# A change to a kernel

A Trainium2 kernel in Tile. Each change is traced through the code before it is run; then its result is given, and at the end why.

## The inputs

From the reference program:

~~~python
kernel_name = 'mk_recurrent_d2_jaxref_r8_8e7c6c'
~~~

The reference program's inputs, by name, type and shape:

~~~text
L0_attn_x: float32 [1, 2048, 128]
L0_attn_Wq: float32 [128, 128]
L0_attn_bq: float32 [128]
L0_attn_Wk: float32 [128, 128]
L0_attn_bk: float32 [128]
L0_attn_Wv: float32 [128, 128]
L0_attn_bv: float32 [128]
L0_ffn_Wqkv: float32 [384, 128]
L0_ffn_bqkv: float32 [384]
L0_ffn_Wo: float32 [128, 128]
L0_ffn_bo: float32 [128]
L0_ffn_g1: float32 [128]
L0_ffn_be1: float32 [128]
L0_ffn_g2: float32 [128]
L0_ffn_be2: float32 [128]
L0_ffn_Wg: float32 [8, 128]
L0_ffn_W1: float32 [8, 128, 512]
L0_ffn_b1: float32 [8, 512]
L0_ffn_W2: float32 [8, 512, 128]
L0_ffn_b2: float32 [8, 128]
L1_attn_W_qkv: float32 [128, 384]
L1_attn_W_out: float32 [128, 128]
L1_ffn_g1: float32 [128]
L1_ffn_g2: float32 [128]
L1_ffn_Wq: float32 [128, 128]
L1_ffn_Wkc: float32 [32, 128]
L1_ffn_Wvc: float32 [32, 128]
L1_ffn_Wo: float32 [128, 128]
L1_ffn_Wr: float32 [8, 128]
L1_ffn_expert_bias: float32 [8]
L1_ffn_sW1: float32 [128, 128]
L1_ffn_sW2: float32 [128, 128]
L1_ffn_sW3: float32 [128, 128]
L1_ffn_eW1: float32 [8, 128, 128]
L1_ffn_eW2: float32 [8, 128, 128]
L1_ffn_eW3: float32 [8, 128, 128]
~~~

## The kernel

This version passes the check below. Parts that the changes do not touch are left out, as marked.

~~~python
import math
from contextlib import ExitStack
import numpy as np
import concourse.bass as bass
import concourse.tile as tile
from concourse import mybir
from concourse.masks import make_identity
from concourse._compat import with_exitstack
F32 = mybir.dt.float32
F32R = mybir.dt.float32r
I32 = mybir.dt.int32
U8 = mybir.dt.uint8
AF = mybir.ActivationFunctionType
ALU = mybir.AluOpType
AX = mybir.AxisListType
PSUM = bass.MemoryType.PSUM
P = 128
T = 2048
NT = T // P
G = 4
NG = NT // G
GW = G * P
E = 8
FC = 4
H0 = 4
DK = P // H0
H1 = 16
HD = P // H1
CS = 64
NC = T // CS
GC = GW // CS
KR = 3 * DK + 2
NS = NT + E - 1
SLOTS = NS * P
WROW = 2 * FC * P + FC + P
WAHEAD = 3
NEG = -1.0e38
PACKS = {
# ... lines 39 to 45 left out
ROWS = [("bo", P), ("g1", P), ("be1", P), ("g2", P), ("be2", P), ("bv", P)]
@with_exitstack
def two_layers(ctx: ExitStack, tc: tile.TileContext, a: dict, out: bass.AP):
    nc = tc.nc
    consts = ctx.enter_context(tc.tile_pool(name="consts", bufs=1))
    weights = ctx.enter_context(tc.tile_pool(name="weights", bufs=1))
    keep = ctx.enter_context(tc.tile_pool(name="keep", bufs=1))
    small = ctx.enter_context(tc.tile_pool(name="small", bufs=4))
    dram = ctx.enter_context(tc.tile_pool(name="dram", bufs=1, space=bass.MemoryType.DRAM))
    ps_av = ctx.enter_context(tc.tile_pool(name="ps_av", bufs=1, space=PSUM))
    ps_ck = ctx.enter_context(tc.tile_pool(name="ps_ck", bufs=6, space=PSUM))
    xs = keep.tile([P, NT, P], F32, tag="xs", name="xs")
    x_in = a["x"].rearrange("(n p) d -> p n d", p=P)
    def load_x(g):
        sl = slice(g * G, (g + 1) * G)
        nc.sync.dma_start(xs[:, sl, :], x_in[:, sl, :])
    c0s, l0s = ExitStack(), ExitStack()
    c0 = c0s.enter_context(tc.tile_pool(name="c0", bufs=1))
    l0 = l0s.enter_context(tc.tile_pool(name="l0", bufs=1, side="right"))
    def pack(name, eng, pool):
        parts = PACKS[name]
        t = pool.tile([P, sum(w for _, w in parts)], F32, tag=name, name=name)
        eng.dma_start(t, a[name])
        lo = 0
        out = {}
        for part, w in parts:
            out[part] = t[:, lo : lo + w]
            lo += w
        return out
# ... lines 75 to 77 left out
    rows_t = c0.tile([P, sum(w for _, w in ROWS)], F32, tag="rows", name="rows")
    nc.scalar.dma_start(rows_t, a["rows"].partition_broadcast(P))
    rows, lo = {}, 0
# ... lines 81 to 86 left out
    ident = consts.tile([P, P], F32, tag="ident", name="ident")
    make_identity(nc, ident)
    causal = consts.tile([P, P], F32, tag="causal", name="causal")
# ... lines 90 to 94 left out
    before_t = consts.tile([P, P], F32, tag="before_t", name="before_t")
# ... lines 96 to 100 left out
    ones_t = consts.tile([P, P], F32, tag="ones_t", name="ones_t")
    nc.vector.memset(ones_t, 1.0)
    rev = consts.tile([P, E], F32, tag="rev", name="rev")
    for e in range(E):
        nc.gpsimd.memset(rev[:, e : e + 1], float(E - e))
    part_i = consts.tile([P, 1], I32, tag="part_i", name="part_i")
    part_f = consts.tile([P, 1], F32, tag="part_f", name="part_f")
    nc.gpsimd.iota(part_i, pattern=[[0, 1]], base=0, channel_multiplier=1)
    nc.vector.tensor_copy(part_f, part_i)
    first_i = consts.tile([P, NS], I32, tag="first_i", name="first_i")
    first_f = consts.tile([P, NS], F32, tag="first_f", name="first_f")
    nc.gpsimd.iota(first_i, pattern=[[P, NS]], base=0, channel_multiplier=0)
    nc.vector.tensor_copy(first_f, first_i)
    def evac(i, dst, src):
        if i % 2 == 0:
            nc.vector.tensor_copy(dst, src)
        else:
            nc.scalar.copy(dst, src)
    def moments(src, tiles, name):
        mv = small.tile([P, len(tiles), 2], F32, tag="mv", name=f"mv_{name}", bufs=6)
        for i, n in enumerate(tiles):
            st = small.tile([P, 6], F32, tag="st", name=f"st_{name}_{n}")
            nc.vector.bn_stats(st, src[:, n, :P])
            nc.vector.bn_aggr(mv[:, i, :], st)
        return mv
    def rsqrt(ve, name):
        shape = [P, ve.shape[1]]
        vh = small.tile(shape, F32, tag="rs_vh", name=f"vh_{name}")
        t = small.tile(shape, F32, tag="rs_t", name=f"t_{name}")
        r = small.tile(shape, F32, tag="rs_r", name=f"r_{name}", bufs=6)
# ... lines 131 to 134 left out
        for _ in range(3):
# ... lines 136 to 139 left out
    def factors(src, tiles, eps, name):
        mv = moments(src, tiles, name)
        ve = small.tile([P, len(tiles)], F32, tag="rs_ve", name=f"ve_{name}")
        nc.vector.tensor_scalar(ve, mv[:, :, 1], eps, None, ALU.add)
        r = rsqrt(ve, name)
        mr = small.tile([P, len(tiles)], F32, tag="mr", name=f"mr_{name}", bufs=6)
        nc.vector.scalar_tensor_tensor(mr, mv[:, :, 0], -1.0, r, ALU.mult, ALU.mult)
        return r, mr
    def scale_shift(dst, src, r, mr):
        nc.gpsimd.tensor_scalar(dst, src, r, mr, ALU.mult, ALU.add)
    def bank(name, pool=None, tag="ck"):
        return (pool or ps_ck).tile([P, GW], F32, tag=tag, name=name)
    def scale_shift_by(i, dst, src, r, mr):
        if i % 2 == 0:
            scale_shift(dst, src, r, mr)
        else:
            nc.scalar.activation(dst, src, AF.Identity, bias=mr, scale=r)
    def by_tile(ps):
        return ps.rearrange("p (j d) -> p j d", j=G)
    def transposed(src, g, name):
        tp = bank(f"tp_{name}_{g}")
        for j in range(G):
            nc.tensor.transpose(tp[:, j * P : (j + 1) * P], src[:, g * G + j, :P], ident)
        return tp
    def spread(row, shape=(P, G, P)):
        return row.unsqueeze(1).to_broadcast(list(shape))
    def first_of_largest(v, pool, name, nt=NT):
        mx = pool.tile([P, nt], F32, tag=f"fl_mx{nt}", name=f"flm_{name}", bufs=2)
        oh = pool.tile([P, nt, E], F32, tag=f"fl_oh{nt}", name=f"flo_{name}", bufs=2)
        cm = pool.tile([P, nt], F32, tag=f"fl_cm{nt}", name=f"flc_{name}", bufs=2)
        whole = [P, nt, E]
        nc.vector.tensor_reduce(mx, v, AX.X, ALU.max)
        nc.vector.tensor_tensor(oh, v, mx.unsqueeze(2).to_broadcast(whole), ALU.is_equal)
        nc.vector.tensor_tensor(oh, oh, rev.unsqueeze(1).to_broadcast(whole), ALU.mult)
        nc.vector.tensor_reduce(cm, oh, AX.X, ALU.max)
        nc.vector.tensor_tensor(oh, oh, cm.unsqueeze(2).to_broadcast(whole), ALU.is_equal)
        return mx, oh
    def gate_stream(z, s, g, th):
        sl = slice(g * G, (g + 1) * G)
        nc.scalar.activation(th, z[:, sl, :], AF.Tanh, scale=0.5)
        nc.vector.scalar_tensor_tensor(th, th, 1.0, z[:, sl, :], ALU.add, ALU.mult)
        nc.vector.scalar_tensor_tensor(th, th, 0.5, s[:, sl, :], ALU.mult, ALU.mult)
        nc.gpsimd.tensor_tensor(xs[:, sl, :], xs[:, sl, :], th, ALU.add)
    wf = l0.tile([P, P], F32, tag="wf", name="wf")
    bf = l0.tile([P, P], F32, tag="bf", name="bf")
# ... lines 185 to 192 left out
    bq_s = l0.tile([P, 1], F32, tag="bq_s", name="bq_s")
    nc.vector.tensor_scalar(bq_s, wa0["bq"], 1.0 / math.sqrt(P), None, ALU.mult)
    xn = l0.tile([P, NT, P], F32, tag="xn", name="xn0")
    xnT = l0.tile([P, T], F32, tag="xnT", name="xnT0")
    y = c0.tile([P, NT, P + 1], F32, tag="y", name="y0")
    yT = l0.tile([P, T], F32, tag="yT", name="yT0")
    lg = l0.tile([P, NT, E], F32, tag="lg", name="lg0")
    qT = c0.tile([P, T], F32, tag="qT", name="qT0")
    kT = c0.tile([P, T], F32, tag="kT", name="kT0")
    val = c0.tile([P, NT, P + 1], F32, tag="val", name="val0")
    s0 = c0.tile([P, NT, P], F32, tag="s0", name="s0")
# ... lines 204 to 207 left out
    def f_x(lo, hi):
        tiles = list(range(lo, hi))
        r, mr = factors(xs, tiles, 1e-5, f"x0_{lo}")
        for i, n in enumerate(tiles):
            scale_shift_by(n, xn[:, n, :], xs[:, n, :], r[:, i : i + 1], mr[:, i : i + 1])
# ... lines 213 to 227 left out
    def f_yT(g):
        cols = slice(g * GW, (g + 1) * GW)
        nc.scalar.activation(
            yT[:, cols], transposed(y, g, "y0"), AF.Identity, bias=wg0["be1"], scale=wg0["g1"]
        )
    def f_lg(g):
        ps = bank(f"lg0_{g}")
        for j in range(G):
            n = g * G + j
            nc.tensor.matmul(
                ps[:, j * E : (j + 1) * E], lhsT=yT[:, n * P : (n + 1) * P], rhs=wg0["wgT"],
                start=True, stop=True,
            )
        nc.vector.tensor_copy(
            lg[:, g * G : (g + 1) * G, :], ps[:, : G * E].rearrange("p (j e) -> p j e", j=G)
        )
# ... lines 244 to 265 left out
    sorted_in = dram.tile([SLOTS, P + 1], F32, tag="sorted_in", name="sorted_in")
    moe_d = dram.tile([T + SLOTS, P], F32, tag="moe_d", name="moe_d")
    slots = sorted_in.rearrange("(n p) d -> p n d", p=P)
    for lo, hi in ((0, 12), (12, NS)):
        blank = c0.tile([P, 12, P + 1], F32, tag="probs", name=f"blank{lo}", bufs=2)
# ... lines 271 to 276 left out
    _, sel = first_of_largest(lg, l0, "g0")
# ... lines 278 to 284 left out
    cum = l0.tile([P, E * NT + 1], F32, tag="cum", name="cum")
# ... lines 286 to 291 left out
    room = small.tile([P, E], F32, tag="room", name="room")
# ... lines 293 to 296 left out
    ends = small.tile([P, E], F32, tag="ends", name="ends")
    nc.vector.tensor_tensor_scan(ends, ones_t[:, :E], room, 0.0, ALU.mult, ALU.add)
    shift = small.tile([P, E], F32, tag="shift", name="shift")
    nc.vector.tensor_tensor(shift, ends, room, ALU.subtract)
    nc.vector.tensor_tensor(shift, shift, lo_e, ALU.subtract)
    whole = [P, NT, E]
    place = l0.tile(whole, F32, tag="place", name="place")
# ... lines 304 to 309 left out
    slot = l0.tile([P, NT], I32, tag="slot", name="slot")
    slot_f = small.tile([P, NT], F32, tag="slot_f", name="slot_f")
    nc.vector.tensor_reduce(slot_f, place, AX.X, ALU.add)
    nc.vector.tensor_copy(slot, slot_f)
    def apart(ins, group):
        tc.declare_no_dep(ins.ins, group=group, reason="each writes rows of its own")
        tc.add_to_no_dep_group(group, ins.ins)
# ... lines 317 to 325 left out
    owner = l0.tile([P, NS, E], F32, tag="owner", name="owner")
# ... lines 327 to 330 left out
    owned = small.tile([P, NS], F32, tag="owned", name="owned")
    nc.vector.tensor_reduce(owned, owner, AX.X, ALU.add)
    nc.vector.tensor_scalar(owned, owned, float(E - 1), float(P), ALU.min, ALU.mult)
    wrow = l0.tile([P, NS], I32, tag="wrow", name="wrow")
# ... lines 335 to 337 left out
    def causal_scores(n):
# ... lines 339 to 341 left out
        mx = small.tile([P, NG], F32, tag="mx", name=f"mx{n}")
        pr = c0.tile([P, T], F32, tag="probs", name=f"probs{n}", bufs=2)
        held = []
        for i, (lo, hi) in enumerate(parts):
# ... lines 346 to 355 left out
        if len(parts) > 1:
            neg = small.tile([P, 1], F32, tag="neg", name=f"neg{n}")
            nc.vector.tensor_reduce(neg, mx[:, : len(parts)], AX.X, ALU.max, negate=True)
        for lo, hi, s in held:
            nc.scalar.activation(pr[:, lo:hi], s[:, : hi - lo], AF.Exp, bias=neg)
        return pr
    def causal_close(n, pr):
        nk = n + 1
        po = bank(f"av{n}", ps_av, ("av2", "to2")[n % 2])
        blocks = [list(range(lo, min(lo + G, nk))) for lo in range(0, nk, G)]
        def turn(i):
            tp = bank(f"pt{n}_{i}")
            for j, k in enumerate(blocks[i]):
                nc.tensor.transpose(
                    tp[:, j * P : (j + 1) * P], pr[:, k * P : (k + 1) * P], ident
                )
            pt = c0.tile([P, GW], F32, tag="pt", name=f"pts{n}_{i}", bufs=3)
            w = len(blocks[i]) * P
            evac(1 if n >= NT - 5 else i + 1, pt[:, :w], tp[:, :w])
            return pt
# ... lines 376 to 386 left out
        rec = small.tile([P, 1], F32, tag="rec", name=f"rec{n}")
# ... lines 388 to 391 left out
    def causal_rows():
        before = None
        for n in range(NT):
            pr = causal_scores(n)
            yield
            if before is not None:
                yield from causal_close(*before)
                closed.append(before[0])
            before = (n, pr)
        yield from causal_close(*before)
        closed.append(before[0])
    closed = []
    def turns(gen, n):
        for _ in range(n):
            if next(gen, "end") == "end":
                break
    wts, xts, ids, hts = {}, {}, {}, {}
    def expert_weights(t):
        w = l0.tile([P, WROW], F32, tag="wt", name=f"wt{t}", bufs=WAHEAD + 1)
        nc.gpsimd.indirect_dma_start(
            out=w, out_offset=None, in_=a["f0_experts"],
            in_offset=bass.IndirectOffsetOnAxis(ap=wrow[:, t : t + 1], axis=0),
        )
        wts[t] = w
    def expert_rows(t):
        k = min(G, NS - t)
        xr = l0.tile([P, G, P + 1], F32, tag="xr", name=f"xr{t}", bufs=3)
        nc.sync.dma_start(
            xr[:, :k, :],
            sorted_in[t * P : (t + k) * P, :].rearrange("(n p) d -> p n d", p=P),
        )
        return xr, k
    def expert_turn(t, xr, k):
        tp = bank(f"xt{t}")
        for j in range(k):
            nc.tensor.transpose(tp[:, j * P : (j + 1) * P], xr[:, j, :P], ident)
        xt = l0.tile([P, GW], F32, tag="xt", name=f"xts{t}", bufs=2)
        nc.vector.tensor_scalar(
            xt[:, : k * P], tp[:, : k * P], wg0["g1"], wg0["be1"], ALU.mult, ALU.add
        )
        for j in range(k):
            xts[t + j] = xt[:, j * P : (j + 1) * P]
            ids[t + j] = xr[:, j, P : P + 1].bitcast(I32)
    def expert_first(t):
        w = wts[t]
        ps = bank(f"eh{t}")
        ht = l0.tile([P, FC, P], F32, tag="ht", name=f"ht{t}", bufs=2)
# ... lines 439 to 443 left out
        for f in range(FC):
            bias = w[:, 2 * FC * P + f : 2 * FC * P + f + 1]
            if f % 2 == 0:
                nc.scalar.activation(ht[:, f, :], ps[:, f * P : (f + 1) * P], AF.Relu, bias=bias)
            else:
                nc.vector.tensor_scalar(
                    ht[:, f, :], ps[:, f * P : (f + 1) * P], bias, 0.0, ALU.add, ALU.max
                )
        hts[t] = ht
    def expert_second(t):
# ... lines 454 to 460 left out
        o = l0.tile([P, P], F32, tag="eo", name=f"eos{t}", bufs=4)
        nc.vector.tensor_tensor(o, ps[:, :P], w[:, 2 * FC * P + FC :], ALU.add)
        apart(
            nc.gpsimd.indirect_dma_start(
                out=moe_d[:, :], out_offset=bass.IndirectOffsetOnAxis(ap=ids.pop(t), axis=0),
                in_=o, in_offset=None,
            ),
            "scatter_out",
# ... lines 469 to 472 left out
    rowsx = expert_rows(0)
    turns(ca, 12)
    for t in range(NS + 1):
        if t < NS:
# ... lines 477 to 485 left out
        if t % 2 == 0:
            turns(ca, 1)
    l0s.close()
    moe = c0.tile([P, NT, P], F32, tag="moe", name="moe")
    for g in range(NG):
        sl = slice(g * G, (g + 1) * G)
        nc.vector.tensor_tensor(y[:, sl, :P], y[:, sl, :P], spread(rows["g1"]), ALU.mult)
        nc.vector.tensor_tensor(y[:, sl, :P], y[:, sl, :P], spread(rows["be1"]), ALU.add)
    for g in range(NG):
        nc.sync.dma_start(
            moe[:, g * G : (g + 1) * G, :],
            moe_d[g * GW : (g + 1) * GW, :].rearrange("(n p) d -> p n d", p=P),
        )
    zr = {}
    def z_stats(i):
        for g in (2 * i, 2 * i + 1):
            sl = slice(g * G, (g + 1) * G)
            nc.gpsimd.tensor_tensor(moe[:, sl, :], moe[:, sl, :], y[:, sl, :P], ALU.add)
        tiles = list(range(i * NT // 2, (i + 1) * NT // 2))
        r, mr = factors(moe, tiles, 1e-5, f"z0_{i}")
        for k, n in enumerate(tiles):
            zr[n] = (r[:, k : k + 1], mr[:, k : k + 1])
    def z_group(g):
        sl = slice(g * G, (g + 1) * G)
        for n in range(g * G, (g + 1) * G):
            scale_shift_by(n, moe[:, n, :], moe[:, n, :], *zr.pop(n))
        nc.vector.tensor_tensor(moe[:, sl, :], moe[:, sl, :], spread(rows["g2"]), ALU.mult)
        nc.gpsimd.tensor_tensor(moe[:, sl, :], moe[:, sl, :], spread(rows["be2"]), ALU.add)
        th = c0.tile([P, G, P], F32, tag="th", name=f"th0_{g}", bufs=2)
        gate_stream(moe, s0, g, th)
# ... lines 516 to 518 left out
    f1_g1, f1_g2, f1_wrT = wl1["g1"], wl1["g2"], wl1["wrT"]
    xn = keep.tile([P, NT, P], F32, tag="xn1", name="xn1")
    s1 = keep.tile([P, NT, P], F32, tag="s1", name="s1")
    comb_d = dram.tile([NG, E, GW], F32, tag="comb_d", name="comb_d")
    parts_d = dram.tile([NG, 2, P, GW], F32, tag="parts_d", name="parts_d")
    r1 = ctx.enter_context(tc.tile_pool(name="r1", bufs=1, side="right", reuse_waits="tile"))
    a1s = ExitStack()
    a1 = a1s.enter_context(tc.tile_pool(name="a1", bufs=1, side="right", reuse_waits="tile"))
    def row(name, dtype=F32):
        return r1.tile([P, GW], dtype, tag="row", name=name, bufs=11)
    def flip(dst, src, name, scale=None, i=0):
        tp = bank(f"tp_{name}")
        for j in range(G):
            nc.tensor.transpose(tp[:, j * P : (j + 1) * P], src[:, j, :], ident)
        if scale is not None:
            nc.vector.tensor_scalar(dst, tp, scale, None, ALU.mult)
        else:
            evac(i, dst, tp)
    def onto_tokens(ps, lhs, w, width):
        for j in range(G):
            nc.tensor.matmul(
                ps[:, j * width : (j + 1) * width], lhsT=lhs[:, j * P : (j + 1) * P], rhs=w,
                start=True, stop=True,
            )
        return ps[:, : G * width].rearrange("p (j w) -> p j w", j=G)
    xnT, nx2T, nxT = {}, {}, {}
    qs = {0: r1.tile([KR, H0, GW], F32R, tag="qs0", name="qs0")}
    ks = r1.tile([KR, T], F32R, tag="ks", name="ks")
    nc.gpsimd.memset(ks[3 * DK :, :].bitcast(F32), 1.0)
    val2 = r1.tile([P, NT, DK], F32, tag="val", name="val2")
    ones = ones_t[:, :DK]
    def load_queries(g):
        for i, j in enumerate((0, 0, 1)):
            nc.sync.dma_start(
                qs[g][i * DK : (i + 1) * DK, :, :].bitcast(F32),
                parts_d[g, j].rearrange("(h k) t -> k h t", h=H0),
            )
    xr1 = {}
    def front_stats(gs):
        n = len(gs) * G
        mv = moments(xs, list(range(gs[0] * G, (gs[-1] + 1) * G)), f"x1_{gs[0]}")
        ve = small.tile([P, 2 * n], F32, tag="rs_ve", name=f"ve_x1_{gs[0]}")
        nc.vector.tensor_scalar(ve[:, :n], mv[:, :, 1], 1e-5, None, ALU.add)
        nc.vector.tensor_scalar(ve[:, n:], mv[:, :, 1], 1.0 + 1e-6, 1e-11, ALU.mult, ALU.add)
        r = rsqrt(ve, f"x1_{gs[0]}").rearrange("p (i j) -> p i j", i=2)
        mr = small.tile([P, 2, n], F32, tag="mr8", name=f"mr_x1_{gs[0]}", bufs=2)
        nc.vector.scalar_tensor_tensor(
            mr, mv[:, :, 0].unsqueeze(1).to_broadcast([P, 2, n]), -1.0, r, ALU.mult, ALU.mult
        )
        for k in range(n):
# ... lines 569 to 571 left out
    def front(g):
        cols = slice(g * GW, (g + 1) * GW)
        tiles = slice(g * G, (g + 1) * G)
        nx = row(f"nx_{g}").rearrange("p (j d) -> p j d", j=G)
        for j in range(G):
            scale_shift_by(j, nx[:, j, :], xs[:, g * G + j, :], *xr1[g * G + j][1])
        yield
        nxT = row(f"nxT_{g}")
        flip(nxT, nx, f"nx_{g}", scale=f1_g1)
        ps = bank(f"k2_{g}")
        nc.tensor.matmul(ps[: 3 * DK, :], lhsT=f1_wkc, rhs=nxT, start=True, stop=True)
        nc.scalar.copy(ks[: 3 * DK, cols], ps[: 3 * DK, :])
        low = slice(DK, 2 * DK)
        nc.vector.tensor_tensor(ks[low, cols], ps[low, :], ks[low, cols].bitcast(F32), ALU.subtract)
        yield
        ps = bank(f"q2_{g}")
        nc.tensor.matmul(ps, lhsT=f1_wqT, rhs=nxT, start=True, stop=True)
        scale = 1.0 / math.sqrt(DK)
        qh, ql = row(f"qh_{g}", F32R), row(f"ql_{g}", F32R)
        nc.scalar.mul(qh, ps, scale)
        nc.vector.scalar_tensor_tensor(ql, ps, scale, qh.bitcast(F32), ALU.mult, ALU.subtract)
        for i, t in enumerate((qh, ql)):
            nc.sync.dma_start(parts_d[g, i], t.bitcast(F32))
        if g == 0:
            load_queries(0)
        yield
        nc.scalar.copy(val2[:, tiles, :], onto_tokens(bank(f"v2_{g}"), nxT, f1_wvcT, DK))
        for n in range(g * G, (g + 1) * G):
            scale_shift_by(n, xn[:, n, :], xs[:, n, :], *xr1[n][0])
        xnT[g] = keep.tile([P, GW], F32, tag="xT", name=f"xnT1_{g}", bufs=2 * NG)
        flip(xnT[g], xn[:, tiles, :], f"xn1_{g}", i=1)
        yield
    hmask = a1.tile([P, H1], F32, tag="hmask", name="hmask")
    half = a1.tile([P, H1 // 2], F32, tag="half", name="half")
    sel1 = a1.tile([GC, GW], F32, tag="sel1", name="sel1")
    for m, pattern, cm, w in (
        (hmask, [[-HD, H1]], 1, HD),
        (sel1, [[1, GW]], -CS, CS),
    ):
        nc.gpsimd.memset(m, 1.0)
# ... lines 612 to 618 left out
        )
    nc.gpsimd.tensor_tensor(half, hmask[:, : H1 // 2], hmask[:, H1 // 2 :], ALU.add)
    late_f = a1.tile([P, CS], F32, tag="late_f", name="late_f")
    late = a1.tile([P, CS], U8, tag="late", name="late")
    nc.gpsimd.memset(late_f, 1.0)
    for c in range(2):
        v = late_f[c * CS : (c + 1) * CS, :]
        nc.gpsimd.affine_select(
            out=v, in_=v, compare_op=ALU.is_gt, fill=0.0, base=0,
            pattern=[[1, CS]], channel_multiplier=-1,
        )
    nc.vector.tensor_copy(late, late_f)
    masked = a1.tile([P, 1], F32, tag="masked", name="masked")
    nc.gpsimd.memset(masked, -65000.0)
    vbs = []
    for b in range(2):
        vb = a1.tile([P, GC, H1 // 2, 2, HD + 1], F32, tag=f"vb{b}", name=f"vb{b}")
        nc.gpsimd.memset(vb, 0.0)
        for i in range(2):
            nc.gpsimd.memset(vb[i * CS : (i + 1) * CS, :, :, i, HD : HD + 1], 1.0)
        vbs.append(vb)
    cumk = a1.tile([P, NC + 1], F32, tag="cumk", name="cumk")
    cumv = a1.tile([P, NC + 1], F32, tag="cumv", name="cumv")
    nc.vector.memset(cumk[:, 0:1], 0.0)
    nc.vector.memset(cumv[:, 0:1], 0.0)
    whole = [P, H1 // 2, CS]
    def chunk_group(g):
        c0 = g * GC
        while g not in xnT:
            yield
        qT, kT = row(f"qT1_{g}"), row(f"kT1_{g}")
        ps = bank(f"q1_{g}")
        nc.tensor.matmul(ps, lhsT=wqkv1[:, 0:P], rhs=xnT[g], start=True, stop=True)
        nc.scalar.mul(qT, ps, HD**-0.5)
        yield
        ps = bank(f"k1_{g}")
        nc.tensor.matmul(ps, lhsT=wqkv1[:, P : 2 * P], rhs=xnT[g], start=True, stop=True)
        nc.scalar.copy(kT, ps)
        xsum = small.tile([P, GC], F32, tag="xsum", name=f"xsum{g}", bufs=2)
        nc.vector.tensor_reduce(xsum, xnT[g].rearrange("p (c k) -> p c k", k=CS), AX.X, ALU.add)
        yield
        ps = bank(f"m1_{g}")
        for i in range(2):
            nc.tensor.matmul(
                ps[:, i * GC : (i + 1) * GC], lhsT=wqkv1[:, (i + 1) * P : (i + 2) * P], rhs=xsum,
                start=True, stop=True,
            )
        m = small.tile([P, 2, GC], F32, tag="cm", name=f"cm{g}", bufs=2)
        nc.vector.tensor_scalar(
            m, ps[:, : 2 * GC].rearrange("p (i c) -> p i c", i=2), 1.0 / CS, None, ALU.mult
        )
        for i, cum in enumerate((cumk, cumv)):
            nc.vector.tensor_tensor_scan(
                cum[:, c0 + 1 : c0 + GC + 1], ones_t[:, :GC], m[:, i, :], cum[:, c0 : c0 + 1],
                ALU.mult, ALU.add,
            )
        ck = a1.tile([P, GC, H1], F32, tag="ckm", name=f"ckm{g}", bufs=2)
        nc.vector.tensor_tensor(
            ck, cumk[:, c0 : c0 + GC].unsqueeze(2).to_broadcast([P, GC, H1]),
            hmask.unsqueeze(1).to_broadcast([P, GC, H1]), ALU.mult,
        )
        yield
        vb = vbs[g % 2]
        for b in range(2):
            ps = ps_ck.tile([P, G, H1 // 2, 2, HD], F32, tag="ck", name=f"vv_{g}_{b}")
            for c in range(G):
                t = (b * G + c) * CS
                for i in range(2):
                    nc.tensor.matmul(
                        ps[i * CS : (i + 1) * CS, c], lhsT=xnT[g][:, t : t + CS],
                        rhs=wqkv1[:, 2 * P : 3 * P], start=True, stop=True,
                    )
            for i in range(2):
                half = slice(i * CS, (i + 1) * CS)
                nc.scalar.copy(vb[half, b * G : (b + 1) * G, :, i, 0:HD], ps[half, :, :, i, :])
            yield
        tp = bank(f"tp_cv{g}")
        nc.tensor.transpose(tp[:GC, :P], cumv[:, c0 : c0 + GC], ident)
        cv = a1.tile([GC, P], F32, tag="cv", name=f"cv{g}", bufs=2)
        nc.vector.tensor_scalar(cv, tp[:GC, :P], 0.5, None, ALU.mult)
        yield
        return qT, kT, vb, ck, cv
    def chunk_scores(n, have):
        qT, kT = have[0], have[1]
        prs = []
        ss = [ps_ck.tile(whole, F32, tag="ck", name=f"ls{n}_{b}") for b in range(2)]
        for i in range(2):
            c = (2 * n + i) % GC
            kx = a1.tile(whole, F32, tag="kx", name=f"kx{n}_{i}", bufs=3)
            nc.gpsimd.tensor_tensor(
                kx, kT[:, c * CS : (c + 1) * CS].unsqueeze(1).to_broadcast(whole),
                half.unsqueeze(2).to_broadcast(whole), ALU.mult,
            )
            for b in range(2):
                of = slice(b * P // 2, (b + 1) * P // 2)
                nc.tensor.matmul(
                    ss[b][i * CS : (i + 1) * CS], lhsT=qT[of, c * CS : (c + 1) * CS], rhs=kx[of],
                    start=True, stop=True,
                )
        for b, s in enumerate(ss):
            nc.vector.copy_predicated(
                s, late.unsqueeze(1).to_broadcast(whole), masked.unsqueeze(2).to_broadcast(whole)
            )
            mx = small.tile([P, H1 // 2], F32, tag="lmx", name=f"lmx{n}_{b}")
            nc.vector.tensor_reduce(mx, s, AX.X, ALU.max, negate=True)
            pr = a1.tile(whole, F32, tag="lp", name=f"lp{n}_{b}", bufs=4)
            for h in range(H1 // 2):
                nc.scalar.activation(pr[:, h, :], s[:, h, :], AF.Exp, bias=mx[:, h : h + 1])
            prs.append(pr)
            yield
        return prs
    def chunk_close(n, prs, have):
        qT, _, vb, ck, cv = have
        pts = []
        for b in range(2):
            tp = ps_ck.tile([P, G, P], F32, tag="ck", name=f"ltp{n}_{b}")
            for j in range(G):
                nc.tensor.transpose(tp[:, j, :], prs[b][:, 2 * j : 2 * j + 2, :], ident)
            pt = a1.tile([P, G, P], F32, tag="lpt", name=f"lpt{n}_{b}", bufs=3)
            nc.scalar.copy(pt, tp)
            pts.append(pt)
            yield
        no = H1 * (HD + 1)
        po = bank(f"lo{n}")
        for i in range(2):
            c = (2 * n + i) % GC
            half = slice(i * CS, (i + 1) * CS)
            for hp in range(H1 // 2):
                w = 2 * (HD + 1)
                nc.tensor.matmul(
                    po[half, hp * w : (hp + 1) * w], lhsT=pts[hp // G][:, hp % G, half],
                    rhs=vb[:, c, hp], start=True, stop=True,
                )
            nc.tensor.matmul(
                po[half, no : no + H1], lhsT=qT[:, c * CS : (c + 1) * CS], rhs=ck[:, c, :],
                start=True, stop=True,
            )
        nc.tensor.matmul(
            po[:, no + H1 : no + H1 + P], lhsT=sel1[:, n % G * P : (n % G + 1) * P], rhs=cv,
            start=True, stop=True,
        )
        loc = po[:, :no].rearrange("p (h w) -> p h w", h=H1)
        rec = small.tile([P, H1], F32, tag="lrec", name=f"lrec{n}")
        sg = small.tile([P, H1], F32, tag="lsg", name=f"lsg{n}")
        nc.vector.reciprocal(rec, loc[:, :, HD])
        nc.scalar.activation(sg, po[:, no : no + H1], AF.Tanh, scale=0.5)
        nc.vector.tensor_scalar(sg, sg, 0.5, 0.5, ALU.mult, ALU.add)
        heads = [P, H1, HD]
        o = s1[:, n, :].rearrange("p (h d) -> p h d", h=H1)
        cr = small.tile(heads, F32, tag="lcr", name=f"lcr{n}")
        nc.vector.tensor_tensor(
            o, loc[:, :, 0:HD], rec.unsqueeze(2).to_broadcast(heads), ALU.mult
        )
        nc.vector.tensor_tensor(
            cr, po[:, no + H1 : no + H1 + P].rearrange("p (h d) -> p h d", h=H1),
            sg.unsqueeze(2).to_broadcast(heads), ALU.mult,
        )
        nc.gpsimd.tensor_tensor(o, o, cr, ALU.add)
        yield
    def chunk_out(g):
        tiles = slice(g * G, (g + 1) * G)
        oT1 = row(f"oT1_{g}")
        flip(oT1, s1[:, tiles, :], f"o1_{g}", i=1)
        yield
        nc.scalar.copy(s1[:, tiles, :], onto_tokens(bank(f"s1_{g}"), oT1, wout1, P))
        yield
    def chunked():
        before = None
        for g in range(NG):
            have = yield from chunk_group(g)
            for n in range(g * G, (g + 1) * G):
                prs = yield from chunk_scores(n, have)
                if before is not None:
                    yield from chunk_close(*before)
                    if before[0] % G == G - 1:
                        yield from chunk_out(before[0] // G)
                before = (n, prs, have)
        yield from chunk_close(*before)
        yield from chunk_out(NG - 1)
    def peaks(b):
        mx = small.tile([P, H0, G, NG], F32, tag="mx2", name=f"mx2_{b}", bufs=2)
        for i, h in [(i, h) for i in range(NG) for h in range(H0)]:
            while i not in xnT:
                yield
            for j in range(G):
                q = qs[b][: 3 * DK, h, j * P : (j + 1) * P]
                s = bank(f"pk{b}_{h}_{j}_{i}")
                nc.tensor.matmul(
                    s, lhsT=q, rhs=ks[: 3 * DK, i * GW : (i + 1) * GW], start=True, stop=True
                )
                nc.vector.tensor_reduce(mx[:, h, j, i : i + 1], s, AX.X, ALU.max)
                yield
        neg = small.tile([P, H0, G], F32, tag="neg2", name=f"neg2_{b}", bufs=2)
        nhl = small.tile([P, 2, H0 * G], F32R, tag="nhl", name=f"nhl_{b}", bufs=2)
        nc.vector.tensor_reduce(neg, mx, AX.X, ALU.max, negate=True)
        neg = neg.rearrange("p h j -> p (h j)")
        nc.vector.tensor_copy(nhl[:, 0, :], neg)
        nc.vector.tensor_tensor(nhl[:, 1, :], neg, nhl[:, 0, :].bitcast(F32), ALU.subtract)
        yield
        tp = bank(f"tp_n{b}")
        rows = 2 * H0 * G
        nc.tensor.transpose(
            tp[:rows, :P], nhl.rearrange("p i r -> p (i r)").bitcast(F32), ident
        )
        nt = small.tile([rows, P], F32R, tag="nt", name=f"nt_{b}", bufs=2)
        nc.vector.tensor_copy(nt, tp[:rows, :P])
        nc.sync.dma_start(
            qs[b][3 * DK :, :, :].rearrange("i h (j q) -> i (h j) q", q=P).bitcast(F32),
            nt.bitcast(F32),
        )
    steps = [(b, k) for b in range(NG) for k in range(NT)]
    exs, boths, accs, sums, raw, oTs = {}, {}, {}, {}, {}, {}
    def scores_of(i, h):
        b, k = steps[i]
        if h % 2 == 0:
            exs[i, h // 2] = f1.tile([P, 2, GW], F32, tag="ex", name=f"ex{b}_{k}_{h}", bufs=8)
        s = bank(f"st{b}_{k}_{h}")
        nc.tensor.matmul(
            s, lhsT=ks[:, k * P : (k + 1) * P], rhs=qs[b][:, h, :], start=True, stop=True
        )
        nc.scalar.activation(exs[i, h // 2][:, h % 2, :], s, AF.Exp)
    def values_of(i):
        b, k = steps[i]
        if k == 0:
            accs[b] = bank(f"av2{b}", ps_av, "av2")
        for h in range(H0):
            nc.tensor.matmul(
                accs[b][h * DK : (h + 1) * DK, :], lhsT=val2[:, k, :], rhs=exs[i, h // 2][:, h % 2, :],
                start=k == 0, stop=k == NT - 1,
            )
        if k == NT - 1:
            raw[b] = row(f"oT2_{b}")
            nc.vector.tensor_copy(raw[b], accs.pop(b))
        if k % 2 == 1:
            boths[i] = []
            for h in range(2):
                both = f1.tile([P, 2, GW], F32, tag="both", name=f"both{b}_{k}_{h}", bufs=3)
                nc.gpsimd.tensor_tensor(both, exs.pop((i - 1, h)), exs.pop((i, h)), ALU.add)
                boths[i].append(both)
    def totals_of(i):
        b, k = steps[i]
# ... lines 860 to 867 left out
        if k == NT - 1:
            rec = row(f"rec2_{b}")
            nc.vector.reciprocal(rec, sums.pop(b))
            oTs[b] = raw.pop(b)
            nc.vector.tensor_tensor(oTs[b], oTs[b], rec, ALU.mult)
    def first_two(g, lg):
        each = [P, G, E]
        m0 = small.tile([P, G], F32, tag="m0", name=f"m0_{g}")
        nc.vector.tensor_reduce(m0, lg, AX.X, ALU.max)
        nc.vector.tensor_tensor(lg, lg, m0.unsqueeze(2).to_broadcast(each), ALU.subtract)
        nc.scalar.activation(lg, lg, AF.Exp)
        nc.vector.tensor_reduce(m0, lg, AX.X, ALU.add)
        nc.vector.reciprocal(m0, m0)
        nc.vector.tensor_tensor(lg, lg, m0.unsqueeze(2).to_broadcast(each), ALU.mult)
        p1, oh1 = first_of_largest(lg, small, f"r1_{g}", G)
        nc.vector.scalar_tensor_tensor(lg, oh1, -4.0, lg, ALU.mult, ALU.add)
        p2, oh2 = first_of_largest(lg, small, f"r2_{g}", G)
        e2 = small.tile([P, G], F32, tag="e2", name=f"e2_{g}")
        c1 = small.tile([P, G], F32, tag="c1", name=f"c1_{g}")
        nc.vector.tensor_tensor(e2, p2, p1, ALU.subtract)
        nc.scalar.activation(e2, e2, AF.Exp)
        nc.vector.tensor_scalar(c1, e2, 1.0, None, ALU.add)
        nc.vector.reciprocal(c1, c1)
        nc.vector.tensor_tensor(e2, e2, c1, ALU.mult)
        nc.vector.tensor_tensor(oh1, oh1, c1.unsqueeze(2).to_broadcast(each), ALU.mult)
        nc.vector.tensor_tensor(oh2, oh2, e2.unsqueeze(2).to_broadcast(each), ALU.mult)
        nc.vector.tensor_tensor(oh1, oh1, oh2, ALU.add)
        return oh1
    def route(g):
        sl = slice(g * G, (g + 1) * G)
        ps = onto_tokens(bank(f"ao2_{g}"), oTs.pop(g), f1_woT, P)
        nc.vector.tensor_tensor(xn[:, sl, :], ps, xn[:, sl, :], ALU.add)
        yield
        mv = moments(xn, list(range(g * G, (g + 1) * G)), f"r2_{g}")
        ms = small.tile([P, G], F32, tag="ms", name=f"ms_r2_{g}")
        nc.vector.tensor_tensor(ms, mv[:, :, 0], mv[:, :, 0], ALU.mult)
        nc.vector.tensor_tensor(ms, ms, mv[:, :, 1], ALU.add)
        nc.vector.tensor_scalar(ms, ms, 1e-6, None, ALU.add)
        r = rsqrt(ms, f"r2_{g}")
        nx = row(f"nx2_{g}").rearrange("p (j d) -> p j d", j=G)
        for j in range(G):
            nc.vector.tensor_scalar(
                nx[:, j, :], xn[:, g * G + j, :], r[:, j : j + 1], None, ALU.mult
            )
        yield
        tp = bank(f"tp_nx2_{g}")
        for j in range(G):
            nc.tensor.transpose(tp[:, j * P : (j + 1) * P], nx[:, j, :], ident)
        hi, lo = [
            keep.tile([P, GW], F32R, tag="xT", name=f"nx2T_{g}_{i}", bufs=2 * NG) for i in range(2)
# ... lines 918 to 932 left out
        lg = small.tile([P, G, E], F32, tag="lg1", name=f"lg1s_{g}")
# ... lines 934 to 937 left out
        tp = bank(f"tp_c{g}")
# ... lines 939 to 944 left out
    ck, pk = chunked(), peaks(0)
# ... lines 946 to 954 left out
    for _ in range(5):
# ... lines 956 to 961 left out
    for _ in front(3):
# ... lines 963 to 966 left out
    f1 = ctx.enter_context(tc.tile_pool(name="f1", bufs=1, reuse_waits="tile"))
    for g in range(1, NG):
        qs[g] = f1.tile([KR, H0, GW], F32R, tag=f"qs{g}", name=f"qs{g}")
        load_queries(g)
    for i, _ in enumerate(pk):
# ... lines 972 to 974 left out
    def weights_in():
        t = ctx.enter_context(tc.tile_pool(name="mo", bufs=1, side="right", reuse_waits="tile"))
        mo.append(t)
        w2 = t.tile([P, E + 1, P], F32, tag="w2", name="w2")
        whl = [t.tile([P, E + 1, 2, P], F32R, tag=f"w{i}", name=f"w{i}") for i in range(2)]
        nc.sync.dma_start(w2, a["f1_experts"][:, :, 2, :])
        mo.extend([*whl, w2])
        for lo in range(0, E + 1, 3):
            es = slice(lo, lo + 3)
            w = t.tile([P, 3, 2, P], F32, tag="w", name=f"w_{lo}", bufs=1)
            nc.sync.dma_start(w, a["f1_experts"][:, es, 0:2, :])
# ... lines 986 to 991 left out
    def product(name, e, i, x):
        ps = bank(name)
        for k, (part, of) in enumerate(((0, 0), (1, 0), (0, 1))):
            nc.tensor.matmul(
                ps, lhsT=mo[1 + part][:, e, i, :], rhs=x[of], start=k == 0, stop=k == 2
            )
        return ps
    def experts(g):
        acc = bank(f"eo1_{g}")
        def close(e, h):
            nc.tensor.matmul(acc, lhsT=mo[3][:, e, :], rhs=h, start=e == 0, stop=e == E)
        before = []
        for e in range(E + 1):
            if e > 0:
                c = mo[0].tile([P, GW], F32, tag="cb", name=f"cb{g}_{e}", bufs=3)
                nc.sync.dma_start(c, comb_d[g, e - 1].partition_broadcast(P))
            gate = product(f"g{g}_{e}", e, 0, nx2T[g])
            h = mo[0].tile([P, GW], F32, tag="h1", name=f"h1_{g}_{e}", bufs=4)
            nc.scalar.activation(h, gate, AF.Tanh, scale=0.5)
            nc.vector.scalar_tensor_tensor(h, h, 1.0, gate, ALU.add, ALU.mult)
            yield
# ... lines 1013 to 1015 left out
            else:
                nc.vector.tensor_tensor(h, h, up, ALU.mult)
                nc.gpsimd.tensor_tensor(h, h, c, ALU.mult)
            before.append((e, h))
            yield
            if len(before) > 2:
                close(*before.pop(0))
                yield
        for b in before:
            close(*b)
        sl = slice(g * G, (g + 1) * G)
        m = mo[0].tile([P, GW], F32, tag="h1", name=f"moe1_{g}", bufs=4)
        nc.scalar.copy(m, acc)
        yield
        tp = ps_ck.tile([P, G, P], F32, tag="ck", name=f"tp_moe{g}")
        for j in range(G):
            nc.tensor.transpose(tp[:, j, :], m[:, j * P : (j + 1) * P], ident)
        nc.vector.tensor_tensor(xn[:, sl, :], tp, xn[:, sl, :], ALU.add)
        yield
        th = mo[0].tile([P, G, P], F32, tag="h1", name=f"th_{g}", bufs=4)
        gate_stream(xn, s1, g, th)
        nc.sync.dma_start(out.rearrange("(n p) d -> p n d", p=P)[:, sl, :], xs[:, sl, :])
        yield
    def some_experts():
        yield from weights_in()
        for g in range(NG - 1):
            yield from experts(g)
    ta, ga = iter(()), iter(())
    for i in range(len(steps) + 3):
        if i < len(steps):
            b, k = steps[i]
            if k == 0 and b + 1 < NG:
                pk = peaks(b + 1)
            if k == 4 and b + 1 == NG:
                turns(ck, 1000)
                a1s.close()
                ga = some_experts()
            for h in range(H0):
                scores_of(i, h)
                if h == 1 or h == 3:
                    turns(pk, 2 + (k % 4 == 0))
                    turns(ck, 1 + h // 2)
            if b + 1 == NG:
                turns(ga, 2)
        if 0 <= i - 1 < len(steps):
            values_of(i - 1)
        if 0 <= i - 3 < len(steps) and steps[i - 3][1] % 2 == 1:
            totals_of(i - 3)
            if steps[i - 3][1] == NT - 1:
                ta = route(steps[i - 3][0])
        if i < len(steps):
            turns(ta, 1)
    for _ in ta:
        turns(ga, 5)
    turns(ga, 1000)
    for _ in experts(NG - 1):
        pass
def _layout(d):
    col = lambda b: b.reshape(P, 1)
    f0 = {k[7:]: v for k, v in d.items() if k.startswith("L0_ffn_")}
    f1 = {k[7:]: v for k, v in d.items() if k.startswith("L1_ffn_")}
    a0 = {k[8:]: v for k, v in d.items() if k.startswith("L0_attn_")}
    parts = {
# ... lines 1079 to 1086 left out
        "layer1": {
            "wqkv": d["L1_attn_W_qkv"], "wout": d["L1_attn_W_out"], "wqT": f1["Wq"].T,
            "wkcT": np.concatenate([f1["Wkc"].T] * 3, axis=1), "wvcT": f1["Wvc"].T,
            "woT": f1["Wo"].T, "wrT": f1["Wr"].T, "eb": np.broadcast_to(f1["expert_bias"], (P, E)),
            "g1": col(f1["g1"]), "g2": col(f1["g2"]),
        },
    }
# ... lines 1094 to 1103 left out
    out["f0_experts"] = np.concatenate(
        [
            f0["W1"],
            f0["W2"].reshape(E, FC, P, P).transpose(0, 2, 1, 3).reshape(E, P, FC * P),
            f0["b1"].reshape(E, FC, P).transpose(0, 2, 1),
            np.broadcast_to(f0["b2"][:, None, :], (E, P, P)),
        ],
        axis=2,
    ).reshape(E * P, WROW)
    out["f1_experts"] = np.stack(
        [
            np.concatenate([f1[f"sW{i}"].T[:, None, :], f1[f"eW{i}"].transpose(2, 0, 1)], axis=1)
            for i in (1, 3, 2)
        ],
        axis=2,
    )
    return {name: np.ascontiguousarray(v) for name, v in out.items()}
def kernel(**inputs):
    import concourse.bacc as bacc
    from concourse.bass_utils import run_bass_kernel_spmd
    arrays = _layout({name: np.asarray(v) for name, v in inputs.items()})
    nc = bacc.Bacc("TRN2", target_bir_lowering=False, num_devices=1)
    aps = {
        name: nc.dram_tensor(
            f"in_{name}_dram", v.shape, mybir.dt.from_np(v.dtype), kind="ExternalInput"
        ).ap()
        for name, v in arrays.items()
    }
    out = nc.dram_tensor("out_0_dram", (T, P), F32, kind="ExternalOutput").ap()
    with tile.TileContext(nc, schedule_with_timeline_sim=True) as tc:
        two_layers(tc, aps, out)
    r = run_bass_kernel_spmd(
# ... lines 1136 to 1139 left out
~~~

## The check

Each version is built for the chip and then run in the instruction-level simulator with its race detector on. The run must end, and the outputs must be finite and agree with the reference within bounds. A version can fail by a data race, a semaphore race, a deadlock, NaN or inf, wrong values, a read of memory that it has not written, or a refusal by the build. The simulator fills memory that was never written with NaN and refuses most reads of bytes that still belong to an earlier tile. Tile gives a tile its slot at its first write; tiles of one tag take their slots in the order in which the code first writes them, while other ready work may be reordered; a deadlock over slots is found when the kernel is built. The race detector takes semaphore waits and drains, with what follows from them, as order. Queue order serves between TensorE's matmuls and transposes, except in the row-tile case below; on another engine it does not order a compute instruction's write after an earlier compute instruction's read, whatever the distance. It also counts as data races, when nothing orders them, two engines on one PSUM bank and 32-partition quadrant, reads included; two matmuls from different row tiles of one tiling mode into one bank and quadrant; and two Pool instructions in which different Q7 cores both read or both write the same 16 partitions, the cores being counted from each operand's start partition. A wait on an engine's compute instruction covers its earlier compute instructions. Most reads of SBUF or PSUM bytes last written under another tensor's name are refused, padding included.

## Change 1, to the kernel above

~~~diff
--- before.py
+++ after.py
@@ -525,7 +525,7 @@
     a1s = ExitStack()
     a1 = a1s.enter_context(tc.tile_pool(name="a1", bufs=1, side="right", reuse_waits="tile"))
     def row(name, dtype=F32):
-        return r1.tile([P, GW], dtype, tag="row", name=name, bufs=11)
+        return r1.tile([P, GW], dtype, tag="row", name=name, bufs=9)
     def flip(dst, src, name, scale=None, i=0):
         tp = bank(f"tp_{name}")
         for j in range(G):
@@ -698,80 +698,83 @@
         nc.vector.tensor_scalar(cv, tp[:GC, :P], 0.5, None, ALU.mult)
         yield
         return qT, kT, vb, ck, cv
-    def chunk_scores(n, have):
-        qT, kT = have[0], have[1]
-        prs = []
-        ss = [ps_ck.tile(whole, F32, tag="ck", name=f"ls{n}_{b}") for b in range(2)]
+    def chunk_keys(n, have):
+        kxs = []
         for i in range(2):
             c = (2 * n + i) % GC
             kx = a1.tile(whole, F32, tag="kx", name=f"kx{n}_{i}", bufs=3)
             nc.gpsimd.tensor_tensor(
-                kx, kT[:, c * CS : (c + 1) * CS].unsqueeze(1).to_broadcast(whole),
+                kx, have[1][:, c * CS : (c + 1) * CS].unsqueeze(1).to_broadcast(whole),
                 half.unsqueeze(2).to_broadcast(whole), ALU.mult,
             )
-            for b in range(2):
-                of = slice(b * P // 2, (b + 1) * P // 2)
-                nc.tensor.matmul(
-                    ss[b][i * CS : (i + 1) * CS], lhsT=qT[of, c * CS : (c + 1) * CS], rhs=kx[of],
-                    start=True, stop=True,
-                )
-        for b, s in enumerate(ss):
-            nc.vector.copy_predicated(
-                s, late.unsqueeze(1).to_broadcast(whole), masked.unsqueeze(2).to_broadcast(whole)
-            )
-            mx = small.tile([P, H1 // 2], F32, tag="lmx", name=f"lmx{n}_{b}")
-            nc.vector.tensor_reduce(mx, s, AX.X, ALU.max, negate=True)
-            pr = a1.tile(whole, F32, tag="lp", name=f"lp{n}_{b}", bufs=4)
-            for h in range(H1 // 2):
-                nc.scalar.activation(pr[:, h, :], s[:, h, :], AF.Exp, bias=mx[:, h : h + 1])
-            prs.append(pr)
-            yield
-        return prs
-    def chunk_close(n, prs, have):
-        qT, _, vb, ck, cv = have
-        pts = []
-        for b in range(2):
-            tp = ps_ck.tile([P, G, P], F32, tag="ck", name=f"ltp{n}_{b}")
-            for j in range(G):
-                nc.tensor.transpose(tp[:, j, :], prs[b][:, 2 * j : 2 * j + 2, :], ident)
-            pt = a1.tile([P, G, P], F32, tag="lpt", name=f"lpt{n}_{b}", bufs=3)
-            nc.scalar.copy(pt, tp)
-            pts.append(pt)
-            yield
-        no = H1 * (HD + 1)
-        po = bank(f"lo{n}")
+            kxs.append(kx)
+        return kxs
+    def chunk_scores(n, b, have, kxs):
+        s = ps_ck.tile(whole, F32, tag="ck", name=f"ls{n}_{b}")
+        of = slice(b * P // 2, (b + 1) * P // 2)
         for i in range(2):
             c = (2 * n + i) % GC
-            half = slice(i * CS, (i + 1) * CS)
-            for hp in range(H1 // 2):
-                w = 2 * (HD + 1)
-                nc.tensor.matmul(
-                    po[half, hp * w : (hp + 1) * w], lhsT=pts[hp // G][:, hp % G, half],
-                    rhs=vb[:, c, hp], start=True, stop=True,
-                )
             nc.tensor.matmul(
-                po[half, no : no + H1], lhsT=qT[:, c * CS : (c + 1) * CS], rhs=ck[:, c, :],
-                start=True, stop=True,
-            )
+                s[i * CS : (i + 1) * CS], lhsT=have[0][of, c * CS : (c + 1) * CS],
+                rhs=kxs[i][of], start=True, stop=True,
+            )
+        nc.vector.copy_predicated(
+            s, late.unsqueeze(1).to_broadcast(whole), masked.unsqueeze(2).to_broadcast(whole)
+        )
+        mx = small.tile([P, H1 // 2], F32, tag="lmx", name=f"lmx{n}_{b}")
+        nc.vector.tensor_reduce(mx, s, AX.X, ALU.max, negate=True)
+        return s, mx
+    def chunk_turn(n, b, pr):
+        tp = ps_ck.tile([P, G, P], F32, tag="ck", name=f"ltp{n}_{b}")
+        for j in range(G):
+            nc.tensor.transpose(tp[:, j, :], pr[:, 2 * j : 2 * j + 2, :], ident)
+        pt = a1.tile([P, G, P], F32, tag="lpt", name=f"lpt{n}_{b}", bufs=3)
+        nc.scalar.copy(pt, tp)
+        return pt
+    def chunk_close(n, pts, have):
+        qT, _, vb, ck, cv = have
+        c = 2 * n % GC
+        w = 2 * 2 * (HD + 1)
+        no = w * H1 // 2
+        nq = no + 2 * H1
+        po = bank(f"lo{n}")
+        for hp in range(H1 // 2):
+            nc.tensor.matmul(
+                po[:, hp * w : (hp + 1) * w], lhsT=pts[hp // G][:, hp % G, :],
+                rhs=vb[:, c : c + 2, hp], start=True, stop=True,
+            )
+            if hp == 3:
+                yield
         nc.tensor.matmul(
-            po[:, no + H1 : no + H1 + P], lhsT=sel1[:, n % G * P : (n % G + 1) * P], rhs=cv,
+            po[:, no:nq], lhsT=qT[:, c * CS : (c + 2) * CS], rhs=ck[:, c : c + 2, :],
             start=True, stop=True,
         )
-        loc = po[:, :no].rearrange("p (h w) -> p h w", h=H1)
+        nc.tensor.matmul(
+            po[:, nq : nq + P], lhsT=sel1[:, n % G * P : (n % G + 1) * P], rhs=cv,
+            start=True, stop=True,
+        )
+        yield
         rec = small.tile([P, H1], F32, tag="lrec", name=f"lrec{n}")
         sg = small.tile([P, H1], F32, tag="lsg", name=f"lsg{n}")
-        nc.vector.reciprocal(rec, loc[:, :, HD])
-        nc.scalar.activation(sg, po[:, no : no + H1], AF.Tanh, scale=0.5)
+        o = s1[:, n, :].rearrange("p (h d) -> p h d", h=H1)
+        cr = small.tile([P, H1, HD], F32, tag="lcr", name=f"lcr{n}")
+        for i in range(2):
+            of = slice(i * CS, (i + 1) * CS)
+            pairs = [CS, H1 // 2, 2, HD]
+            loc = po[of, :no].rearrange("p (h i j w) -> p h i j w", h=H1 // 2, i=2, j=2)[:, :, i]
+            r = rec[of].rearrange("p (h j) -> p h j", j=2)
+            nc.vector.reciprocal(r, loc[:, :, :, HD])
+            nc.scalar.activation(
+                sg[of], po[of, no + i * H1 : no + (i + 1) * H1], AF.Tanh, scale=0.5
+            )
+            nc.vector.tensor_tensor(
+                o[of].rearrange("p (h j) d -> p h j d", j=2), loc[:, :, :, 0:HD],
+                r.unsqueeze(3).to_broadcast(pairs), ALU.mult,
+            )
         nc.vector.tensor_scalar(sg, sg, 0.5, 0.5, ALU.mult, ALU.add)
-        heads = [P, H1, HD]
-        o = s1[:, n, :].rearrange("p (h d) -> p h d", h=H1)
-        cr = small.tile(heads, F32, tag="lcr", name=f"lcr{n}")
         nc.vector.tensor_tensor(
-            o, loc[:, :, 0:HD], rec.unsqueeze(2).to_broadcast(heads), ALU.mult
-        )
-        nc.vector.tensor_tensor(
-            cr, po[:, no + H1 : no + H1 + P].rearrange("p (h d) -> p h d", h=H1),
-            sg.unsqueeze(2).to_broadcast(heads), ALU.mult,
+            cr, po[:, nq : nq + P].rearrange("p (h d) -> p h d", h=H1),
+            sg.unsqueeze(2).to_broadcast([P, H1, HD]), ALU.mult,
         )
         nc.gpsimd.tensor_tensor(o, o, cr, ALU.add)
         yield
@@ -786,14 +789,35 @@
         before = None
         for g in range(NG):
             have = yield from chunk_group(g)
+            kxs = chunk_keys(g * G, have)
             for n in range(g * G, (g + 1) * G):
-                prs = yield from chunk_scores(n, have)
+                now, prs, pts = kxs, [], []
+                if n % G + 1 < G:
+                    kxs = chunk_keys(n + 1, have)
+                for b in range(2):
+                    s, mx = chunk_scores(n, b, have, now)
+                    yield
+                    if before is not None:
+                        pts.append(chunk_turn(before[0], b, before[1][b]))
+                        yield
+                    pr = a1.tile(whole, F32, tag="lp", name=f"lp{n}_{b}", bufs=4)
+                    for h in range(H1 // 2):
+                        nc.scalar.activation(
+                            pr[:, h, :], s[:, h, :], AF.Exp, bias=mx[:, h : h + 1]
+                        )
+                        if h % 4 == 3:
+                            yield
+                    prs.append(pr)
                 if before is not None:
-                    yield from chunk_close(*before)
+                    yield from chunk_close(before[0], pts, before[2])
                     if before[0] % G == G - 1:
                         yield from chunk_out(before[0] // G)
                 before = (n, prs, have)
-        yield from chunk_close(*before)
+        pts = []
+        for b in range(2):
+            pts.append(chunk_turn(before[0], b, before[1][b]))
+            yield
+        yield from chunk_close(before[0], pts, before[2])
         yield from chunk_out(NG - 1)
     def peaks(b):
         mx = small.tile([P, H0, G, NG], F32, tag="mx2", name=f"mx2_{b}", bufs=2)
@@ -831,7 +855,7 @@
     def scores_of(i, h):
         b, k = steps[i]
         if h % 2 == 0:
-            exs[i, h // 2] = f1.tile([P, 2, GW], F32, tag="ex", name=f"ex{b}_{k}_{h}", bufs=8)
+            exs[i, h // 2] = f1.tile([P, 2, GW], F32, tag="ex", name=f"ex{b}_{k}_{h}", bufs=7)
         s = bank(f"st{b}_{k}_{h}")
         nc.tensor.matmul(
             s, lhsT=ks[:, k * P : (k + 1) * P], rhs=qs[b][:, h, :], start=True, stop=True
@@ -1052,9 +1076,8 @@
                 ga = some_experts()
             for h in range(H0):
                 scores_of(i, h)
-                if h == 1 or h == 3:
-                    turns(pk, 2 + (k % 4 == 0))
-                    turns(ck, 1 + h // 2)
+                turns(pk, 1)
+                turns(ck, 1 + (h == 3))
             if b + 1 == NG:
                 turns(ga, 2)
         if 0 <= i - 1 < len(steps):
~~~

### Trace

1. The hunks, in order:
 - `row`: tag "row" falls from 11 to 9 slots of [128, 512] F32.
 - `chunk_scores` is split into `chunk_keys` (tag "kx", 3 slots) and `chunk_scores` (one "ck" bank, "lmx"); `chunk_turn` ("ck", "lpt") comes out of `chunk_close`.
 - `chunk_close` now makes full 128-row matmuls into `po`, with new columns; it writes `rec`, `sg`, `o` by halves and has its yields at other places.
 - `chunked`: builds keys one `n` ahead, interleaves turns with exps, and closes with `pts`.
 - `scores_of`: tag "ex" falls from 8 to 7 slots.
 - Main loop: `turns(pk, 1)` and `turns(ck, 1 + (h == 3))` after every `h`, in place of larger turns at h = 1 and 3.

2. Row slots. Can 9 slots block? In the chunk code, a group boundary holds `qT1_g`, `qT1_{g+1}`, `kT1_{g+1}` and then `oT1_g`, so about 4. One `front` holds `nx`, `nxT`, `qh`, `ql`, so at most 4. That makes 8 for one front beside the chunk code. Lines 946 to 966, which interleave the fronts, are partly left out, so this count carries no fault and only some residual doubt. Later, `oT2_b`, `rec2_b` and `nx2_b` add at most 3 to the chunk's 4.

3. Keys. `chunk_keys(n+1)` comes before the matmuls that read `kx{n}_0`. With 3 slots, n=0 takes slots 0 and 1, `kx1_0` takes slot 2, and `kx1_1` has to wait for a release. Does it wait on itself? `kx0_0` is released by the two matmuls of `chunk_scores(0, 0)` and `(0, 1)` that use it; they need `kx0_0`, `qT` and a "ck" bank. None of these needs `kx1_1`, whose only readers are in n=1. A middle trip is the same, and the last n of a group builds no keys. Other ready work may be scheduled past the waiting write, so no cycle forms here. Inside `chunk_keys`, `half` is the enclosing [128, 8] tile, because that function binds no local `half`.

4. Output columns in `chunk_close`. HD = 8, so `w` = 36, `no` = 36*16//2 = 288, `nq` = 320, and the end is 448 of 512 columns: one bank. `c = 2 * n % GC` gives 0, 2, 4, 6, so `c : c + 2` stays within 8. `rhs=vb[:, c : c + 2, hp]` has 2*2*9 = 36 columns, equal to the output. The rearrange "(h i j w)" gives 8*2*2*9 = 288, and `[:, :, i]` picks, for rows of half i, the product with chunk c+i. The gate is taken at `no + i * H1`, which matches `ck[:, c : c + 2, :]` as 32 columns. The cross products are finite and not used. Every column of 0..447 is written on all 128 partitions before the reads.

5. Operands there. `loc[:, :, :, 0:HD]` is [64, 8, 2, 8] with steps 36, 9, 1: three free dimensions. The Trainium skill's page on DVE scalar operands calls the two-tensor layout three 3-D patterns, which holds these. Partitions start at 0 or 64 for input, scalar and output alike. The tensor_tensor has one PSUM input (`loc`), and `r` is in SBUF. All matmuls into `po` have K=128 row tiles except the `cv` one, which has K=8 at row 0; each starts and stops by itself, so cleared bits lose no partial sum.

6. "lp" and "lpt". `chunk_turn(before[0], b, ...)` reads the old `lp` before the next is made; at most 3 or 4 are live in 4 slots. `pts` holds 2 of 3 "lpt" slots until the close. `s` holds one of 6 "ck" banks across yields, and `po` holds one when no `s` is live. No shortage follows.

7. "ex" at 7. Trip i makes two tiles, and `values_of(i - 1)` follows. For i even, the tiles of i-2, i-1 and i are live: 6. For i odd, only i-1 and i: 4. Seven suffice.

8. Progress of `ck`. Yields per n rise from 5 to 8 + 3 = 11; a group has about 6 + 44 + 2 = 52, so 208 in all. Turns are 5 a step, and `turns(ck, 1000)` at b=3, k=4 finishes the rest before `a1s.close()`. That place closes.

9. Progress of `pk`. At `k == 0`, `pk = peaks(b + 1)`. How many turns does it need? Its loop covers 4*4 pairs (i, h), each with 4 values of j and a `yield`: 64 yields. The wait `while i not in xnT` adds none, since all fronts have run. Call 65 makes `neg` and `nhl` and yields. Call 66 does the transpose, the copy to `nt`, and the DMA into `qs[b][3 * DK :, :, :]`.
 Before the change, turns at h=1 and h=3 were 2+2 a step, and 3+3 for k = 0, 4, 8, 12: 12*4 + 4*6 = 72, above 66. Now they are 4 a step: 16*4 = 64. With b=0: k=0 gives calls 1 to 4, k=7 gives 29 to 32, and k=15 gives 61 to 64. Call 64 stops at the yield after the last peak reduction.

10. Does anything finish it? At b=1, k=0, `pk = peaks(b + 1)` replaces the generator before the next turns. The printed main loop has no other drain. The earlier `for i, _ in enumerate(pk)` handles only `peaks(0)`. So calls 65 and 66 for block 1 never happen.

11. Who else writes rows 96 and 97 of `qs[1]`? `load_queries` writes `i * DK : (i + 1) * DK` for i = 0, 1, 2, that is rows 0..95. The memset is on `ks[3 * DK :, :]`, not on `qs`. `scores_of` for b=1, k=0 reads `rhs=qs[b][:, h, :]` with KR = 98 rows. Rows 96 and 97 are thus read in a matmul with no writer under that name. `qs1` lies in pool `f1`, opened late; those bytes either were never written or hold an earlier tile's data.

12. Weighing: the unwritten rows of `qs[1]` are met on every schedule at step 16. The row-slot count in step 2 is only a possibility and rests partly on unseen lines. The forecast is a refused read of unwritten or foreign bytes at the first score matmul of block 1; NaN would be its form if the bytes were merely never written and let through.

Verdict before the run: it reads memory that it has not written, or goes out of bounds (chance of passing: 3 in 100).

### Result

The version read memory that it had not written, or went out of bounds.

~~~text
RuntimeError: Attempt to read data for sbuf tensor qs1_2488 (id: 405) accessed memory that's potentially conflicting with
  - rows_86 (line 78, id: 8)
~~~

## Why change 1 failed

Another version passed the same check. Against the failing version:

~~~diff
--- before.py
+++ after.py
@@ -1076,7 +1076,7 @@
                 ga = some_experts()
             for h in range(H0):
                 scores_of(i, h)
-                turns(pk, 1)
+                turns(pk, 1 + (h == 3))
                 turns(ck, 1 + (h == 3))
             if b + 1 == NG:
                 turns(ga, 2)
~~~

`peaks(b)` yields 4·4·4 = 64 times in its peak loop and once more after `nhl`. Only the 66th call runs the DMA into `qs[b][3 * DK :, :, :]`, rows 96 and 97. The old loop gave 12·4 + 4·6 = 72 calls per block. `turns(pk, 1)` gives 16·4 = 64. At `k == 0` of block 1, `pk = peaks(b + 1)` drops the unfinished generator. `scores_of` then passes `qs[b][:, h, :]`, all KR = 98 rows, to the matmul, while `load_queries` wrote only rows 0 to 95. Rows 96 and 97 of `qs1` still hold bytes of `rows_86`, and the read is refused. The message names both tensors; that the reader is the first score matmul of block 1 is likely.

The deciding rule, that most reads of SBUF or PSUM bytes last written under another tensor's name are refused, comes from the check's description, and the message shows it for this read.

The repair `turns(pk, 1 + (h == 3))` gives 5·16 = 80 calls, at least 66, so the DMA is issued. That is a cure.

A chip may be harmed too: by the code, `ks` rows from `3 * DK` are 1.0, so stale values replace the negated peak before `Exp`. A shift common to a query may cancel in the later division, but nothing then bounds `Exp`. Not run on a chip.

The trace in hindsight. Steps 9 to 11 decided it: 64 loop yields, 66 calls needed, 72 before, 64 after, no other drain, and rows 96 and 97 without a writer. Each recounts correctly.

Step 1 is wrong in one detail: only the `pk` turns at h = 1 and 3 were larger before; the `ck` turns there were already 1 and 2, and the change adds turns at h = 0 and 2. The verdict does not rest on it. 

Step 12 left open whether the bytes were unwritten or foreign; the message settles foreign, `rows_86`.

The passing version keeps the printed row, "ex", "kx" and output-column code, so its pass settles the doubt of step 2 about 9 slots for the check. That doubt rested on left-out lines around the fronts, and its later count on the partly omitted `totals_of` and `route`.

To carry over. When a change alters how often a generator is advanced, count its yields plus the final call against the calls given before it is replaced, and check what its tail writes.
